# A change to a kernel

A Trainium2 kernel in raw Bass. Each change is traced through the code before it is run; then its result is given, and at the end why.

## The inputs

From the reference program:

~~~python
kernel_name = 'mk_gps_d1_gnn_r8_82fce6'
~~~

The reference program's inputs, by name, type and shape:

~~~text
x: float32 [6250, 256]
src: int32 [106250]
dst: int32 [106250]
edge_attr_16: float32 [106250, 16]
L0_gnn_W1: float32 [256, 256]
L0_gnn_att_src1: float32 [8, 32]
L0_gnn_att_dst1: float32 [8, 32]
L0_gnn_W_e1: float32 [16, 256]
L0_gnn_att_e1: float32 [8, 32]
L0_gnn_b1: float32 [256]
L0_gnn_W2: float32 [256, 256]
L0_gnn_att_src2: float32 [8, 32]
L0_gnn_att_dst2: float32 [8, 32]
L0_gnn_W_e2: float32 [16, 256]
L0_gnn_att_e2: float32 [8, 32]
L0_gnn_b2: float32 [256]
L0_mix_W_qkv: float32 [256, 768]
L0_mix_b_qkv: float32 [768]
L0_mix_W_out: float32 [256, 256]
L0_mix_b_out: float32 [256]
L0_ffn_router_w1: float32 [256, 128]
L0_ffn_router_b1: float32 [128]
L0_ffn_router_w2: float32 [128, 6]
L0_ffn_router_b2: float32 [6]
L0_ffn_expert_w1: float32 [6, 256, 256]
L0_ffn_expert_b1: float32 [6, 256]
L0_ffn_expert_w2: float32 [6, 256, 256]
L0_ffn_expert_b2: float32 [6, 256]
L0_ffn_expert_w3: float32 [6, 256, 256]
L0_ffn_expert_b3: float32 [6, 256]
~~~

## The kernel

This version passes the check below. Parts that the changes do not touch are left out, as marked.

~~~python
from contextlib import ExitStack
import numpy as np
import concourse.bass as bass
from concourse import mybir
F32 = mybir.dt.float32
BF16 = mybir.dt.bfloat16
I32 = mybir.dt.int32
U32 = mybir.dt.uint32
ALU = mybir.AluOpType
ACT = mybir.ActivationFunctionType
AX = mybir.AxisListType
P = 128
N = 6250
# ... lines 14 to 19 left out
NB = 50
NP = NB * P
GT = P // H
NG = -(-E // (P * GT))
# ... lines 24 to 28 left out
WIN = P + 1
BIG = 1e38
# ... lines 31 to 33 left out
CH = 2 * P
# ... lines 35 to 43 left out
def build(nc, x, src_t, dst_t, dst_g, first_row, last_row, edge_b, W1, as1, ad1, We1, ae1, b1, W2, as2, ad2, We2,
          ae2, b2, Wqkv, bqkv, Wout, bout, rw1, rb1, rw2, rb2, ew1, eb1, ew2, eb2, ew3, eb3, out):
    with ExitStack() as top:
# ... lines 47 to 57 left out
        same = sb("same", [P, NG, P + 1], BF16)
# ... lines 59 to 67 left out
        row_iota = sb("row_iota", [P, P])
# ... lines 69 to 85 left out
        slots = nc.dram_tensor("slots", (TT * P, F), F32).ap()
# ... lines 87 to 99 left out
def prepare(nc, sb, pb, sem, v):
    ident, sep, same = v["ident"], v["sep"], v["same"]
    begins, ends_sep, ends_same, fix_rows = v["begins"], v["ends_sep"], v["ends_same"], v["fix_rows"]
    src_sb, rel, islast, first_sb = v["src_sb"], v["rel"], v["islast"], v["first_sb"]
    row_iota, hsel = v["row_iota"], v["hsel"]
    wext, wedge, gbias = v["wext"], v["wedge"], v["gbias"]
    wq, bq, vw, bvw, cst = v["wq"], v["bq"], v["vw"], v["bvw"], v["cst"]
    with ExitStack() as ctx:
        def tmp(name, shape, dt=F32):
            return sb(name, shape, dt, ctx)
# ... lines 110 to 150 left out
        load(first_b[:], v["first_row"].broadcast_to((P, T)))
        load(last_b[:], v["last_row"].broadcast_to((P, T)))
# ... lines 153 to 156 left out
        for k in range(GT):
            load(dg[H * k:H * k + H], v["dst_g"][:, k, :].unsqueeze(0).broadcast_to((H, NG, P)))
        for l in range(2):
            W, a_s, a_d, W_e, a_e = ((v[f"{n}{l + 1}"]) for n in ("W", "as", "ad", "We", "ae"))
            load(wext[:, :, l, 0:F], W.rearrange("(a p) f -> p a f", p=P))
            for j, a in enumerate((a_s, a_d, a_e)):
                load(att[:, 3 * l + j, :], a.rearrange("(a h) c -> a (h c)", a=1).broadcast_to((P, F)))
# ... lines 164 to 169 left out
        load(bq[:], bqkv[:, 0:F].broadcast_to((P, F)))
        load(wv[:], Wqkv[:, 2 * F:3 * F].rearrange("(a p) f -> p a f", p=P))
        load(wo[:], v["Wout"].rearrange("(a p) f -> p a f", p=P))
        load(bo[:], v["bout"].rearrange("(a f) -> a f", a=1).broadcast_to((P, F)))
# ... lines 174 to 184 left out
        def _(pool):
            nc.gpsimd.iota(pcol[:], pattern=[[0, 1]], base=0, channel_multiplier=1).then_inc(s_iota, 1)
            nc.gpsimd.iota(irow[:], pattern=[[1, P]], base=0, channel_multiplier=0).then_inc(s_iota, 1)
            nc.gpsimd.iota(ihead[:].rearrange("p a (h c) -> p a h c", c=C), pattern=[[4, 2], [1, 4], [0, C]],
# ... lines 189 to 194 left out
            nc.gpsimd.tensor_scalar(sep[:], same[:], BIG, -BIG, ALU.mult, ALU.add).then_inc(s_sep, 1)
        @block.vector
        def _(vec):
# ... lines 198 to 202 left out
            nc.vector.tensor_copy(row_iota[:], irow[:])
# ... lines 204 to 207 left out
            nc.vector.tensor_scalar(ident[:], row_iota[:], bitsf[:, 3:4], None, ALU.is_equal)
            nc.vector.tensor_scalar(bmask[:], row_iota[:, 0:H], bitsf[:, 2:3], None, ALU.is_equal)
# ... lines 210 to 214 left out
            nc.vector.memset(same[:, :, 0:1], 0.0)
            nc.vector.memset(same[:, :, P:P + 1], 0.0)
# ... lines 217 to 221 left out
            nc.vector.tensor_tensor(same[:, :, 1:P], dg[:, :, 1:P], dg[:, :, 0:P - 1], ALU.is_equal).then_inc(s_same, 1)
            vec.drain()
            nc.vector.tensor_single_scalar(ends_sep[:], begins[:], -BIG, ALU.mult)
            nc.vector.tensor_scalar(ends_same[:], begins[:], -1.0, 1.0, ALU.mult, ALU.add)
            for l in range(2):
                for j, to in ((0, wext[:, :, l, F:F + H]), (1, wext[:, :, l, F + H:ROW])):
                    nc.vector.tensor_tensor(prod[:], wext[:, :, l, 0:F],
                                            att[:, 3 * l + j, :].unsqueeze(1).broadcast_to((P, 2, F)), ALU.mult)
# ... lines 230 to 232 left out
                nc.vector.tensor_tensor(prod[:, 0, :], we[:, l, :], att[:, 3 * l + 2, :], ALU.mult)
# ... lines 234 to 236 left out
                nc.vector.tensor_tensor(wedge[:, l], we_h[:, l, :].unsqueeze(1).broadcast_to((P, H, H)),
                                        bmask[:].unsqueeze(2).broadcast_to((P, H, H)), ALU.mult)
# ... lines 239 to 241 left out
            nc.vector.tensor_single_scalar(means[:, 0:3], means[:, 0:3], 1.0 / F, ALU.mult)
# ... lines 243 to 246 left out
            for a in range(2):
                nc.vector.tensor_scalar(bvb[:, a, :], ones[:], bv[:, a:a + 1], None, ALU.mult)
# ... lines 249 to 269 left out
def blocks(nc, sb, pb, sem, v):
# ... lines 271 to 273 left out
    with ExitStack() as ctx:
        def tmp(name, shape, dt=F32):
            return sb(name, shape, dt, ctx)
# ... lines 277 to 314 left out
        def run(eng, step):
# ... lines 316 to 323 left out
        def _(sp):
            sp.dma_start(wk[:], v["Wqkv"][:, F:2 * F].rearrange("(a p) f -> p a f", p=P)).then_inc(s["w_in"], 16)
            sp.dma_start(bk[:], v["bqkv"].rearrange("(a f) -> a f", a=1)[:, F:2 * F].broadcast_to((P, F))).then_inc(s["w_in"], 16)
# ... lines 327 to 329 left out
            def fetch(n, q):
                sp.wait_ge(s["xn"], n + 1)
                sp.dma_start(xb[:, q], x[bass.ds(n * CH, CH), :].rearrange("(b p) f -> p b f", p=P)).then_inc(s[f"x{q}"], 16)
# ... lines 333 to 337 left out
        def _(pool):
            nc.gpsimd.iota(inode[:], pattern=[[P, NB]], base=0, channel_multiplier=1).then_inc(s["mask"], 1)
            with pool.Fori(0, NCH) as n:
                pool.wait_ge(s["mv"], n + 1)
                nc.gpsimd.tensor_tensor(rstd[:], epsb[:], cst[:, 0:1].broadcast_to((P, 2)), ALU.pow).then_inc(s["rstd"], 1)
            pool.wait_ge(s["fin"], 1)
            nc.gpsimd.tensor_tensor(inv[:], norm[:], cst[:, 1:2].broadcast_to((P, 2)), ALU.pow).then_inc(s["finp"], 1)
        @block.vector
        def _(vec):
# ... lines 347 to 355 left out
            nc.vector.tensor_single_scalar(kmean[:], kmean[:], 1.0 / F, ALU.mult)
# ... lines 357 to 370 left out
            def normalise(n, u):
# ... lines 372 to 375 left out
                for b in range(2):
                    op = nc.vector.tensor_scalar(xn[:, u, b, 0:F], xb[:, q, b, :], mv[:, b, 0:1], rstd[:, b:b + 1],
                                                 ALU.subtract, ALU.mult)
                op.then_inc(s["xn"], 1)
            def centre(n):
                vec.wait_ge(s["k"], n + 1)
                nc.vector.tensor_tensor(kc[:], ps_k[:].rearrange("p (b f) -> p b f", b=2),
                                        bk[:].unsqueeze(1).broadcast_to((P, 2, F)), ALU.add).then_inc(s["kc"], 1)
            def keys(n, q):
# ... lines 385 to 387 left out
                nc.vector.reciprocal(inv[:], inv[:])
                vec.drain()
                nc.vector.tensor_tensor(inv[:], inv[:], nmask[:, bass.ds(2 * n, 2)], ALU.mult)
                vec.drain()
                vec.wait_ge(s["kx"], n + 1)
                for b in range(2):
                    nc.vector.tensor_scalar(k2r[:, q, b, :], k2[:, b, :], inv[:, b:b + 1], None, ALU.mult)
                vec.drain()
                nc.vector.tensor_tensor(k4[:, q], k2r[:, q], k2r[:, q], ALU.mult).then_inc(s["k2r"], 1)
# ... lines 397 to 406 left out
            run(vec, step)
# ... lines 408 to 415 left out
            nc.vector.reciprocal(inv[:], inv[:])
            vec.drain()
            nc.vector.tensor_single_scalar(inv[:], inv[:], float(N) ** -0.5, ALU.mult)
            vec.drain()
            for a in range(2):
                op = nc.vector.tensor_scalar(kxs[:, a, :], ps_kx[a][:, 0:F + 1], inv[:, a:a + 1], None, ALU.mult)
# ... lines 422 to 429 left out
        def _(act):
# ... lines 431 to 444 left out
            def rows(n, q, h):
# ... lines 446 to 452 left out
                act.dma_start(table[bass.ds(n * CH, CH), :].rearrange("(b p) f -> p b f", p=P), row[:, q]
# ... lines 454 to 464 left out
            run(act, step)
# ... lines 466 to 468 left out
        def _(pe):
# ... lines 470 to 475 left out
                        op = nc.tensor.transpose(turn[:, a * CH + b * P:a * CH + b * P + P], xn[:, u, b, a * P:a * P + P], ident[:])
                op.then_inc(s["turned"], 1)
            def key_products(n):
                pe.wait_ge(s["copied"], n + 1)
                if not isinstance(n, int) or n > 0:
                    pe.wait_ge(s["kc"], n)
                for b in range(2):
                    for a in range(2):
                        op = nc.tensor.matmul(ps_k[:, b * F:b * F + F], xnT[:, a, b * P:b * P + P], wk[:, a, :],
                                              start=(a == 0), stop=(a == 1))
                op.then_inc(s["k"], 1)
            def row_products(n):
                pe.wait_ge(s["rectified"], n + 1)
                if not isinstance(n, int) or n > 0:
                    pe.wait_ge(s["rowc"], n)
                for b in range(2):
                    for a in range(2):
                        op = nc.tensor.matmul(ps_row[b][:, 0:ROW], hT[:, a, b * P:b * P + P], wext[:, a, 0, :],
                                              start=(a == 0), stop=(a == 1))
                op.then_inc(s["row"], 1)
            def sums(n, u, first=False, end=False):
                pe.wait_ge(s["k2r"], n + 2)
                for b in range(2):
                    for a in range(2):
                        nc.tensor.matmul(ps_kx[a][:, 0:F + 1], k2r[:, u % 2, b, a * P:a * P + P], xn[:, u, b, :],
                                         start=first and b == 0, stop=end and b == 1, skip_group_check=True)
                        op = nc.tensor.matmul(ps_kx[a][:, F + 1:F + 2], k4[:, u % 2, b, a * P:a * P + P], ones[:], start=False,
                                              stop=end and b == 1, skip_group_check=True)
                op.then_inc(s["kx"], 1)
            def step(n, u, h, more=True):
                key_products(n)
                if not isinstance(n, int) or n > 0:
                    sums(n - 1, (u + 3) % 4, first=isinstance(n, int) and n == 1)
                if more:
                    turns(n + 1, (u + 1) % 4)
                row_products(n)
            pe.sem_inc(s["kx"], 2)
            pe.sem_inc(s["row"], 1)
            pe.wait_ge(s["setup"], 1)
            turns(0, 0)
            run(pe, step)
            sums(NCH - 1, (NCH - 1) % 4, end=True)
            pe.wait_ge(s["fin"], 2)
            pe.wait_ge(s["rowc"], NCH)
            for b in range(2):
                for a in range(2):
                    nc.tensor.transpose(ps_end[:, b * F + a * P:b * F + a * P + P], kxs[:, a, b * P:b * P + P], ident[:])
            for a in range(2):
                nc.tensor.transpose(ps_k[0:1, a * P:a * P + P], kxs[:, a, F:F + 1], ident[:])
            for b in range(2):
                op = nc.tensor.matmul(ps_row[0][0:1, 0:F], bv2[:, b:b + 1], wvo[:, b, :], start=(b == 0), stop=(b == 1))
            op.then_inc(s["fins"], 1)
            pe.wait_ge(s["fin"], 3)
            for a in range(2):
                for b in range(2):
                    nc.tensor.matmul(turn[:, a * F:a * F + F], kxT[:, b, a * P:a * P + P], vw[:, b, :],
                                     start=(b == 0), stop=False)
                op = nc.tensor.matmul(turn[:, a * F:a * F + F], ksT[:, a * P:a * P + P], bvwk[:], start=False, stop=True)
            op.then_inc(s["fins"], 1)
def edges(nc, sb, pb, sem, v):
    layer = v["layer"]
    ident, acc, sep, same, ends = v["ident"], v["acc"], v["sep"], v["same"], v["ends"]
    parts, src_sb, rel, islast = v["parts"], v["src_sb"], v["rel"], v["islast"]
    first_sb, row_iota, wedge = v["first_sb"], v["row_iota"], v["wedge"]
    table = v["table"][layer]
    with ExitStack() as ctx:
        def tmp(name, shape, dt=F32):
            return sb(f"e{layer}_{name}", shape, dt, ctx)
        idx = tmp("idx", [P, 2, GT], I32)
        rows = [tmp(f"rows{q}", [P, GT, ROW]) for q in range(2)]
        win = tmp("win", [P, 2, GT, H])
        eattr = tmp("eattr", [P, 2, 2, P])
        hot = tmp("hot", [P, 2, GT, WIN])
        hotT = tmp("hotT", [P, 4, P])
        sepg = tmp("sepg", [P, P + 1], BF16)
        al = tmp("al", [P, P])
        lr = tmp("lr", [P, P])
# ... lines 553 to 566 stand in the diff
        s = {n: sem(f"e{layer}_{n}", ctx) for n in names}
        s_on = sem(f"e{layer}_on", ctx)
        ctx.callback(clear_semaphores, nc, [*s.values(), s_on])
        block = ctx.enter_context(nc.Block())
        def plain(eng):
            eng.wait_ge(s_on, 1)
        @block.sync
        def _(sp):
            first = [sp.alloc_register(f"e{layer}_sp{k}") for k in range(GT)]
            def fetch(g, q):
                sp.wait_ge(s["scores"], g + 1)
                plain(sp)
                sp.reg_load(first, first_sb[0:1, bass.ds(g * GT, GT)])
                for k in range(GT):
                    at = sp.snap(first[k], min_val=0, max_val=N)
                    sp.dma_start(win[:, q, k, :], table[bass.ds(at, P), F + H:ROW]).then_inc(s[f"win{q}"], 16)
                sp.dma_start(eattr[:, q], v["edge_b"][:, bass.ds(g * 2, 2), :]).then_inc(s[f"eattr{q}"], 16)
            with sp.Fori(0, NG // 2) as i:
                for q in range(2):
                    fetch(2 * i + q, q)
        @block.gpsimd
        def _(pool):
            pool.sem_inc(s_on, 1)
            def gather(g, q):
                pool.wait_ge(s["idx"], g + 1)
                for k in range(GT):
                    pool.wait_ge(s["msg"], 16 * g + k + 1)
                    pool.nop(nofuse=True)
                    nc.gpsimd.indirect_dma_start(
                        out=rows[q][:, k, :], out_offset=None, in_=table,
                        in_offset=bass.IndirectOffsetOnAxis(ap=idx[:, q, k:k + 1], axis=0)).then_inc(s[f"rows{q}"], 16)
            with pool.Fori(0, NG // 2) as i:
                for q in range(2):
# ... lines 600 to 612 stand in the diff
                if k == 0:
                    vec.wait_ge(s["probT"], g + 1)
                vec.wait_ge(s["sum"], 16 * g + 16 + k - 3)
                nc.vector.tensor_tensor(
                    msg[:, k % 4, :].rearrange("p (h c) -> p h c", c=C),
                    rows[q][:, k, 0:F].rearrange("p (h c) -> p h c", c=C),
                    ps_pr[q][:, H * k:H * k + H].unsqueeze(2).broadcast_to((P, H, C)), ALU.mult).then_inc(s["msg"], 1)
            def indices(g, q):
                nc.vector.tensor_copy(idx[:, q, :], src_sb[:, bass.ds(g * GT, GT)]).then_inc(s["idx"], 1)
            def leaky(g, q, i, more=True):
                vec.wait_ge(s[f"rows{q}"], 256 * i + 256)
                if more:
                    indices(g + 2, q)
                vec.wait_ge(s["scores"], g + 3)
                plain(vec)
                nc.vector.tensor_tensor(al[:].rearrange("p (k h) -> p k h", h=H),
                                        ps_al[:, 0:P].rearrange("p (k h) -> p k h", h=H), rows[q][:, :, F:F + H], ALU.add)
                vec.drain()
                nc.vector.scalar_tensor_tensor(lr[:], al[:], 0.2, al[:], ALU.mult, ALU.max).then_inc(s["leaky"], 1)
            def highest(g):
                nc.vector.tensor_copy(sepg[:], sep[:, bass.ds(g, 1), :].rearrange("p a b -> p (a b)"))
                vec.drain()
                vec.wait_ge(s["turned"], g + 1)
                nc.vector.tensor_tensor_scan(peak[:], sepg[:, 0:P], ps_al[:, P:2 * P], -BIG, ALU.add, ALU.max)
                vec.drain()
            def less_highest(g):
                nc.vector.tensor_tensor_scan(seg[:, ::-1], sepg[:, 1:P + 1][:, ::-1], peak[:, ::-1], -BIG, ALU.add, ALU.max)
# ... lines 640 to 671 stand in the diff
                        highest(n)
# ... lines 673 to 704 stand in the diff
            step(NG - 2, 0, NG // 2 - 1, ahead=False)
            step(NG - 1, 1, NG // 2 - 1, softmax=False, ahead=False)
        @block.scalar
        def _(act):
            first = [act.alloc_register(f"e{layer}_act{k}") for k in range(GT)]
# ... lines 710 to 718 stand in the diff
                plain(act)
                nc.scalar.activation(acc[:, :, bass.ds(at[k], P)], ps_sum[k % 4][:, :, 0:P], ACT.Copy).then_inc(s["window"], 1)
                nc.scalar.activation(parts[:, bass.ds(g * GT + k, 1)].rearrange("p t a b -> p (t a) b"),
                                     ps_sum[k % 4][:, :, 0:P + 1:P], ACT.Copy).then_inc(s["taken"], 1)
            def step(g, q, softmax=True, ahead=True):
                act.reg_load(first, first_sb[0:1, bass.ds(g * GT, GT)])
                at = [act.snap(first[k], min_val=0, max_val=N) for k in range(GT)]
                for k in range(GT):
                    window(g, k, at)
# ... lines 728 to 734 stand in the diff
            act.sem_inc(s["taken"], 4)
# ... lines 736 to 742 stand in the diff
                step(2 * i, 0)
                step(2 * i + 1, 1)
            step(NG - 2, 0, ahead=False)
            step(NG - 1, 1, softmax=False, ahead=False)
        @block.tensor
        def _(pe):
            def turn_hot(g, q, r):
                pe.wait_ge(s["hot"], 4 * g + r + 1)
                for k in range(4):
                    op = nc.tensor.transpose(ps_hot[:, k * P:k * P + P], hot[:, q, 4 * r + k, 0:P], ident[:])
                op.then_inc(s["hotT"], 1)
            def scores(g, q, r, i):
                if r == 0:
                    if not isinstance(g, int) or g > 0:
                        pe.wait_ge(s["less"], g)
                    pe.wait_ge(s[f"win{q}"], 256 * i + 256)
                    pe.wait_ge(s[f"eattr{q}"], 16 * i + 16)
                    for a in range(2):
                        nc.tensor.matmul(ps_al[:, 64 * a:64 * a + 64], eattr[:, q, a, :],
                                         wedge[:, layer].rearrange("p b h -> p (b h)"), start=(a == 0), stop=False,
                                         skip_group_check=True)
                pe.wait_ge(s["hotTc"], 4 * g + r + 1)
                for k in range(4):
                    m = H * (4 * r + k)
                    op = nc.tensor.matmul(ps_al[:, m:m + H], hotT[:, k, :], win[:, q, 4 * r + k, :], start=False,
                                          stop=(r == 3 and k == 3), skip_group_check=True)
                if r == 3:
                    op.then_inc(s["scores"], 1)
            def turn_alpha(g):
                pe.wait_ge(s["leaky"], g + 1)
                nc.tensor.transpose(ps_al[:, P:2 * P], lr[:], ident[:]).then_inc(s["turned"], 1)
            def turn_prob(g, q):
                pe.wait_ge(s["prob"], g + 1)
                nc.tensor.transpose(ps_pr[q][:, 0:P], prob[:], ident[:]).then_inc(s["probT"], 1)
            def total(g, q, k):
                pe.wait_ge(s["msg"], 16 * g + 32 + k + 1)
                pe.wait_ge(s["taken"], 16 * g + k + 1)
                for a in range(2):
                    op = nc.tensor.matmul(ps_sum[k % 4][:, a, 0:WIN], msg[:, k % 4, a * P:a * P + P], hot[:, q, k, :],
                                          start=(a == 0), stop=True, skip_group_check=True)
                op.then_inc(s["sum"], 1)
            def step(g, q, i, softmax=True, ahead=True):
                n, p, m, j = g + 1, 1 - q, g + 2, i + 1
                for k in range(GT):
                    total(g, q, k)
                    if softmax and k == 1:
                        turn_hot(n, p, 3)
                    if softmax and k == 2:
                        scores(n, p, 3, None)
                    if softmax and k == 6:
                        turn_alpha(n)
                    if ahead and k in (9, 10, 15):
                        scores(m, q, {9: 0, 10: 1, 15: 2}[k], j)
                    if ahead and k in (5, 9, 14):
                        turn_hot(m, q, {5: 0, 9: 1, 14: 2}[k])
                    if softmax and k == 13:
                        turn_prob(n, p)
            def ahead_of_all(g, rounds):
                for r in range(rounds):
                    turn_hot(g, g, r)
                    scores(g, g, r, 0)
            pe.sem_inc(s["sum"], 16)
            pe.sem_inc(s["scores"], 2)
            ahead_of_all(0, 4)
            turn_alpha(0)
            turn_prob(0, 0)
            ahead_of_all(1, 3)
            with pe.Fori(0, NG // 2 - 1) as i:
                step(2 * i, 0, i)
                step(2 * i + 1, 1, i)
            step(NG - 2, 0, NG // 2 - 1, ahead=False)
            step(NG - 1, 1, NG // 2 - 1, softmax=False, ahead=False)
def join(nc, sb, pb, sem, v):
    layer, acc, ends, parts = v["layer"], v["acc"], v["ends"], v["parts"]
    ident, hsel, wext, gbias, fix_rows = v["ident"], v["hsel"], v["wext"], v["gbias"], v["fix_rows"]
    begins, sep, same = v["begins"], v["ends_sep"], v["ends_same"]
# ... lines 819 to 822 left out
    with ExitStack() as ctx:
        def tmp(name, shape, dt=F32):
            return sb(f"j{layer}_{name}", shape, dt, ctx)
# ... lines 826 to 829 left out
        ex, weight = fwd, mx
# ... lines 831 to 838 left out
        ps = [pb(f"j{layer}_{q}", [P, 512], ctx) for q in range(4)]
        ps_row = [[pb(f"j{layer}_row{q}{k}", [P, 512], ctx) for k in range(2)] for q in range(2)]
        names = ("pick", "picked", "less", "ex", "weight", "inv", "spread", "taken", "total", "hT", "row", "rowc",
# ... lines 842 to 846 left out
        def _(sp):
            def store(n, q):
                sp.wait_ge(s["rowc"], n + 3)
                sp.dma_start(result[bass.ds(n * CH, CH), :].rearrange("(b p) f -> p b f", p=P), row[:, q]
# ... lines 851 to 867 left out
        def _(pe):
            def pick(what, f):
# ... lines 870 to 872 left out
                for k in range(4):
                    m = H * (4 * f + k)
                    op = nc.tensor.matmul(ps[f][0:H, 2 * NG * k:2 * NG * k + 2 * NG], ident[:, m:m + H], ends[:, :, :, what],
                                          start=True, stop=True, skip_group_check=True)
                op.then_inc(s["pick"], 1)
            def spread(of, half, f, bank):
                nc.tensor.matmul(ps[bank][:, 0:Q], hsel[0:H, half, :], of[:, f * Q:f * Q + Q], start=True, stop=True
# ... lines 880 to 932 left out
        def _(act):
            def entries(t):
                return t.rearrange("p (g f k e) -> p f k g e", g=NG, f=4, k=4)
            def picked(what, f):
                act.wait_ge(s["pick"], 4 * what + f + 1)
                nc.scalar.activation(entries((mx, sm)[what][:])[:, f],
                                     ps[f][0:H, 0:Q].rearrange("p (k g e) -> p k g e", k=4, e=2), ACT.Copy
                                     ).then_inc(s["picked"], 1)
            def biased(n, q):
                act.wait_ge(s["row"], n + 1)
                act.wait_ge(s["on"], 1)
                for h in range(2):
                    op = nc.scalar.activation(hT[:, q, h, :], acc[:, h, bass.ds(n * CH, CH)], FUNC,
# ... lines 946 to 966 left out
            act.wait_ge(s["less"], 1)
            nc.scalar.activation(ex[:], top[:], ACT.Exp).then_inc(s["ex"], 1)
# ... lines 969 to 981 left out
        def _(vec):
            vec.wait_ge(s["picked"], 4)
            nc.vector.tensor_tensor_scan(fwd[:], sep[0:H, 0:L], mx[:], -BIG, ALU.add, ALU.max)
            vec.drain()
            nc.vector.tensor_tensor_scan(top[:, ::-1], sep[0:H, 1:L + 1][:, ::-1], fwd[:, ::-1], -BIG, ALU.add, ALU.max)
            vec.drain()
            nc.vector.tensor_tensor(top[:], mx[:], top[:], ALU.subtract).then_inc(s["less"], 1)
            vec.wait_ge(s["picked"], 8)
            vec.wait_ge(s["ex"], 1)
            nc.vector.tensor_tensor(weight[:], ex[:], sm[:], ALU.mult)
            vec.drain()
            nc.vector.tensor_tensor(weight[:, 1:L:2], weight[:, 1:L:2], begins[0:H, 1:L:2], ALU.mult).then_inc(s["weight"], 1)
            vec.wait_ge(s["weight"], 1)
            nc.vector.tensor_tensor_scan(fwd[:], same[0:H, 0:L], weight[:], 0.0, ALU.mult, ALU.add)
            vec.drain()
            nc.vector.tensor_tensor_scan(top[:, ::-1], sep[0:H, 1:L + 1][:, ::-1], fwd[:, ::-1], -BIG, ALU.add, ALU.max)
# ... lines 998 to 1000 left out
            nc.vector.reciprocal(inv[:], inv[:]).then_inc(s["inv"], 1)
            for half in range(2):
                for f in range(4):
                    vec.wait_ge(s["spread"], 4 * half + f + 1)
                    nc.vector.tensor_tensor(
                        a[:, f * Q:f * Q + Q].rearrange("p (t e) -> p t e", e=2),
                        ps[f][:, 0:Q].rearrange("p (t e) -> p t e", e=2),
                        parts[:, f * Q // 2:f * Q // 2 + Q // 2, half, :], ALU.mult).then_inc(s["taken"], 1)
                vec.drain()
                nc.vector.tensor_tensor_scan(b[:], same[:, 0:L], a[:], 0.0, ALU.mult, ALU.add)
                vec.drain()
                nc.vector.tensor_tensor(b[:], b[:], begins[:, 1:L + 1], ALU.mult)
                vec.drain()
                nc.vector.tensor_tensor_scan(a[:, ::-1], same[:, 1:L + 1][:, ::-1], b[:, ::-1], 0.0, ALU.mult, ALU.add)
# ... lines 1015 to 1017 left out
            for half in range(2):
                for f in range(2):
                    vec.wait_ge(s["spread"], 8 + 2 * half + f + 1)
                    op = nc.vector.tensor_tensor(total[:, half, f * Q:f * Q + Q], total[:, half, f * Q:f * Q + Q],
                                                 ps[2 * half + f][:, 0:Q], ALU.mult)
# ... lines 1023 to 1033 left out
def front(nc, sb, pb, sem, v):
# ... lines 1035 to 1037 left out
    with ExitStack() as ctx:
        def tmp(name, shape, dt=F32):
            return sb("f_" + name, shape, dt, ctx)
# ... lines 1041 to 1072 left out
        later += [(eb3[:], v["eb3"].rearrange("(a e) f -> a e f", a=1).broadcast_to((P, NEXP, F)))]
        small = [(rw1[:], v["rw1"].rearrange("(a p) f -> p a f", p=P)),
                 (rb1[:], v["rb1"].rearrange("(p b) -> p b", b=1)), (rw2[:], v["rw2"]),
                 (rb2[:], v["rb2"].rearrange("(a f) -> a f", a=1).broadcast_to((P, NEXP)))]
# ... lines 1077 to 1079 left out
        for j in range(TT // 12):
            later.append((slots[j * 12 * P:(j + 1) * 12 * P, :].rearrange("(b p) f -> p b f", p=P),
                           zero[:].unsqueeze(1).broadcast_to((P, 12, F))))
        @block.sync
        def _(sp):
            def step(n, i, k):
# ... lines 1086 to 1089 left out
                if there(n + 2):
                    q, at = (k + 2) % 2, (n + 2) * CH
                    sp.wait_ge(s["base"], n + 3)
                    sp.dma_start(xb[:, q], x[bass.ds(at, CH), :].rearrange("(b p) f -> p b f", p=P)).then_inc(s[f"x{q}"], 16)
                    sp.dma_start(cb[:, q], conv[bass.ds(at, CH), :].rearrange("(b p) f -> p b f", p=P)).then_inc(s[f"c{q}"], 16)
                if there(n - 1):
                    sp.wait_ge(s["x2"], n)
                    sp.dma_start(x2_out[bass.ds((n - 1) * CH, CH), :].rearrange("(b p) f -> p b f", p=P), x2[:, (k - 1) % 4]
# ... lines 1098 to 1104 left out
        def _(pool):
            nc.gpsimd.memset(zero[:], 0.0).then_inc(s["zero"], 1)
            def step(n, i, k):
                m, q, u = n + 2, (k + 2) % 2, (k + 2) % 4
                if there(m):
                    pool.wait_ge(s["eps"], m + 1)
                    nc.gpsimd.tensor_tensor(rstd[:, 0], eps[:, 0], cst[:, 0:1].broadcast_to((P, 2)), ALU.pow).then_inc(s["rstd"], 1)
                if there(n + 1):
                    pool.wait_ge(s["qss"], n + 2)
                    nc.gpsimd.tensor_tensor(qs[:, 4:6], qs[:, 2:4], cst[:, 1:2].broadcast_to((P, 2)), ALU.pow).then_inc(s["qsr"], 1)
                if there(m):
# ... lines 1116 to 1125 left out
                    nc.gpsimd.tensor_tensor(x2[:, u], x2[:, u], bvw[:].unsqueeze(1).broadcast_to((P, 2, F)), ALU.add
                                            ).then_inc(s["base"], 1)
                if there(n):
                    pool.wait_ge(s["eps2"], n + 1)
                    nc.gpsimd.tensor_tensor(rstd[:, 1], eps[:, 1], cst[:, 0:1].broadcast_to((P, 2)), ALU.pow).then_inc(s["rstd2"], 1)
            run_chunks(pool, step)
        @block.vector
        def _(vec):
# ... lines 1134 to 1141 left out
            def centred(src, to, w, done):
                for b in range(2):
                    op = nc.vector.tensor_scalar(to[:, b, :], src[:, b, :], mv[:, w, b, 0:1], rstd[:, w, b:b + 1],
                                                 ALU.subtract, ALU.mult)
                op.then_inc(s[done], 1)
            def step(n, i, k):
# ... lines 1148 to 1153 left out
                if there(n + 1):
                    vec.wait_ge(s["q"], n + 2)
                    nc.vector.tensor_tensor(qc[:], ps_q[:].rearrange("p (b f) -> p b f", b=2),
                                            bq[:].unsqueeze(1).broadcast_to((P, 2, F)), ALU.add).then_inc(s["qc"], 1)
                if there(n - 2):
                    vec.wait_ge(s["lg"], n - 1)
                    nc.vector.tensor_tensor(logits[:, bass.ds(2 * n - 4, 2), :],
                                            ps_r[:, CH:CH + 2 * NEXP].rearrange("p (b e) -> p b e", b=2),
                                            rb2[:].unsqueeze(1).broadcast_to((P, 2, NEXP)), ALU.add).then_inc(s["lgc"], 1)
# ... lines 1163 to 1171 left out
                if there(n + 1):
# ... lines 1173 to 1175 left out
                    nc.vector.reciprocal(qs[:, 6:8], qs[:, 0:2])
                    vec.drain()
                    vec.wait_ge(s["qsr"], n + 2)
                    nc.vector.tensor_tensor(qs[:, 4:6], qs[:, 4:6], qs[:, 6:8], ALU.mult)
# ... lines 1180 to 1182 left out
                    nc.vector.reciprocal(qs[:, 4:6], qs[:, 4:6])
                    vec.drain()
                    nc.vector.tensor_tensor(qs[:, 4:6], qs[:, 4:6], qs[:, 6:8], ALU.mult)
                    vec.drain()
                    for b in range(2):
                        op = nc.vector.tensor_scalar(q2[:, b, :], q2[:, b, :], qs[:, 4 + b:5 + b], None, ALU.mult)
# ... lines 1189 to 1200 left out
        def _(act):
            def turned(ps, to, wait, at, done):
                act.wait_ge(s[wait], at)
                nc.scalar.activation(to, ps[:].rearrange("p (a m) -> p a m", a=2), ACT.Copy).then_inc(s[done], 1)
            def step(n, i, k):
# ... lines 1206 to 1221 left out
                if there(n - 1):
                    turned(ps_y, yT[:], "yt", n, "ytc")
                    nc.scalar.activation(yn_all[:, bass.ds(2 * n - 2, 2), :], yn[:, (k - 1) % 2], ACT.Copy).then_inc(s["kept"], 1)
# ... lines 1225 to 1231 left out
        def _(pe):
            def turn(of, ps, done):
                for a in range(2):
                    for b in range(2):
                        op = nc.tensor.transpose(ps[:, a * CH + b * P:a * CH + b * P + P], of[:, b, a * P:a * P + P], ident[:])
# ... lines 1237 to 1290 left out
def dispatch(nc, sb, pb, sem, v):
    row_iota, logits, yn_all, slots = (v[k] for k in ("row_iota", "logits", "yn_all", "slots"))
    weight, place, owner = v["weight"], v["place"], v["owner"]
    with ExitStack() as ctx:
        def tmp(name, shape, dt=F32):
            return sb("d_" + name, shape, dt, ctx)
        top = tmp("top", [P, NB, 8])
        prob = tmp("prob", [P, NB, 8])
# ... lines 1299 to 1303 left out
        both = tmp("both", [P, NB, NEXP])
# ... lines 1305 to 1322 left out
        s_iota, s_less, s_ex, s_gap, s_e, s_both, s_ps, s_place, s_put = (
            sem("d_" + n, ctx) for n in ("iota", "less", "ex", "gap", "e", "both", "ps", "place", "put"))
        block = ctx.enter_context(nc.Block())
        @block.gpsimd
        def _(pool):
            nc.gpsimd.iota(pcol[:], pattern=[[0, 1]], base=0, channel_multiplier=1).then_inc(s_iota, 1)
            nc.gpsimd.iota(it[:], pattern=[[1, TT + 4]], base=0, channel_multiplier=0).then_inc(s_iota, 1)
# ... lines 1330 to 1337 left out
        def _(act):
            act.wait_ge(s_less, 1)
            nc.scalar.activation(prob[:, :, 0:NEXP], logits[:], ACT.Exp).then_inc(s_ex, 1)
            act.wait_ge(s_gap, 1)
            nc.scalar.activation(a2[:], a1[:], ACT.Exp).then_inc(s_e, 1)
# ... lines 1343 to 1349 left out
        def _(vec):
            nc.vector.memset(prob[:, :, NEXP:8], -1.0)
# ... lines 1352 to 1355 left out
            nc.vector.tensor_tensor(logits[:], logits[:], a1[:].unsqueeze(2).broadcast_to((P, NB, NEXP)), ALU.subtract
# ... lines 1357 to 1361 left out
            nc.vector.tensor_scalar(below[:], row_iota[:], pcolf[:], None, ALU.is_gt)
            vec.wait_ge(s_ex, 1)
            nc.vector.tensor_reduce(a1[:], prob[:, :, 0:NEXP], AX.X, ALU.add)
            vec.drain()
            nc.vector.reciprocal(a1[:], a1[:])
            vec.drain()
            nc.vector.tensor_tensor(prob[:, :, 0:NEXP], prob[:, :, 0:NEXP], a1[:].unsqueeze(2).broadcast_to((P, NB, NEXP)),
                                    ALU.mult)
            vec.drain()
            for b in range(NB):
                nc.vector.max(top[:, b, :], prob[:, b, :])
            vec.drain()
            for b in range(NB):
                nc.vector.max_index(at8[:, b, :], top[:, b, :], prob[:, b, :])
# ... lines 1376 to 1379 left out
            for j in range(2):
                nc.vector.tensor_tensor(sel[:, j], row_iota[:, 0:NEXP].unsqueeze(1).broadcast_to((P, NB, NEXP)),
                                        atf[:, :, j:j + 1].broadcast_to((P, NB, NEXP)), ALU.is_equal)
# ... lines 1383 to 1387 left out
            nc.vector.reciprocal(weight[:, :, 0], a1[:])
            vec.drain()
            nc.vector.tensor_tensor(weight[:, :, 1], weight[:, :, 0], a2[:], ALU.mult)
            vec.wait_ge(s_ps, 1)
            blocks_of = ps_block[:, 0:NB * NEXP].rearrange("p (b e) -> p b e", e=NEXP)
            for e in range(NEXP):
                nc.vector.tensor_tensor_scan(upto[:, e, :], onb[:], blocks_of[:, :, e], 0.0, ALU.mult, ALU.add)
# ... lines 1395 to 1403 left out
            nc.vector.tensor_tensor_scan(ends[:], onb[:, 0:NEXP], tilesf[:], 0.0, ALU.mult, ALU.add)
            vec.drain()
            nc.vector.tensor_tensor(tilesf[:], ends[:], tilesf[:], ALU.subtract)
            nc.vector.tensor_tensor(past[:], itf[:].unsqueeze(2).broadcast_to((P, TT + 4, NEXP - 1)),
                                    ends[:, 0:NEXP - 1].unsqueeze(1).broadcast_to((P, TT + 4, NEXP - 1)), ALU.is_ge)
            vec.drain()
            nc.vector.tensor_reduce(ownf[:], past[:], AX.X, ALU.add)
            nc.vector.tensor_single_scalar(tilesf[:], tilesf[:], float(P), ALU.mult)
# ... lines 1412 to 1416 left out
            nc.vector.tensor_tensor(pos[:], pos[:], tilesf[:].unsqueeze(1).broadcast_to((P, NB, NEXP)), ALU.add)
            vec.drain()
            for j in range(2):
                nc.vector.tensor_tensor(pick[:], sel[:, j], pos[:], ALU.mult)
# ... lines 1421 to 1424 left out
def experts(nc, sb, pb, sem, v):
    ident, slots, made, owner = v["ident"], v["slots"], v["made"], v["owner"]
    ew, eb, eb3 = v["ew"], v["eb"], v["eb3b"]
    with ExitStack() as ctx:
        def tmp(name, shape, dt=F32):
            return sb("x_" + name, shape, dt, ctx)
# ... lines 1431 to 1444 left out
        def _(sp):
            def load(t, k):
                sp.wait_ge(s["yt"], t + 1)
                sp.dma_start(y[:, k, :], slots[bass.ds(t * P, P), :]).then_inc(s[f"y{k}"], 16)
            def store(t, k):
                sp.wait_ge(s["oc"], t + 3)
                sp.dma_start(made[bass.ds(t * P, P), :], res[:, k, :]).then_inc(s[f"out{k}"], 16)
# ... lines 1452 to 1465 left out
        def _(act):
# ... lines 1467 to 1469 left out
            with act.Fori(0, TT // 4) as i:
                act.reg_load(regs, owner[0:1, bass.ds(4 * i, 4)])
                for k in range(4):
# ... lines 1473 to 1481 left out
                    for a in range(2):
                        op = nc.scalar.activation(h1[:, a, :], ps_1[q][:, a * P:a * P + P], ACT.Relu,
                                                  bias=eb[:, 0, bass.ds(e, 1), a:a + 1].rearrange("p e a -> p (e a)"))
                    op.then_inc(s["h1c"], 1)
        @block.vector
        def _(vec):
            regs = [vec.alloc_register(f"x_vec{k}") for k in range(6)]
            def weights(k, e):
                nc.vector.tensor_copy(w[:, k % 2].rearrange("p m a f -> p m (a f)"),
                                      ew[:, 0:2, bass.ds(e, 1)].rearrange("p m e a f -> p m (e a f)")).then_inc(s["w"], 1)
            def four(i, first):
                vec.reg_load(regs, owner[0:1, bass.ds(4 * i, 6)])
# ... lines 1494 to 1498 left out
                for k in range(4):
# ... lines 1500 to 1504 left out
                    for a in range(2):
                        op = nc.vector.tensor_scalar(h2[:, a, :], ps_2[q][:, a * P:a * P + P],
                                                     eb[:, 1, bass.ds(e, 1), a:a + 1].rearrange("p e a -> p (e a)"), 0.0,
# ... lines 1508 to 1514 left out
                    nc.vector.tensor_tensor(res[:, k, :], ps_3[q][:, 0:F], eb3[:, bass.ds(e, 1), :].rearrange("p e f -> p (e f)"),
# ... lines 1516 to 1522 left out
        def _(pe):
# ... lines 1524 to 1530 left out
            def products(k, m, ps, of, done):
                for a in range(2):
                    for h in range(2):
                        op = nc.tensor.matmul(ps[k % 2][:, a * P:a * P + P], w[:, k % 2, m, h, a * P:a * P + P],
# ... lines 1535 to 1545 left out
            def third(t, k, e):
# ... lines 1547 to 1549 left out
                for h in range(2):
                    op = nc.tensor.matmul(ps_3[k % 2][:, 0:F], h2[:, h, :],
                                          ew[:, 2, bass.ds(e, 1), h, :].rearrange("p e f -> p (e f)"), start=(h == 0), stop=(h == 1))
                op.then_inc(s["o"], 1)
            def four(i, begin=False, end=False):
                pe.reg_load(regs, owner[0:1, bass.ds(4 * i, 4)])
# ... lines 1556 to 1576 left out
def combine(nc, sb, pb, sem, v):
    made, x2_out, weight, place, out = v["made"], v["x2_out"], v["weight"], v["place"], v["out"]
    BL = 5
    with ExitStack() as ctx:
# ... lines 1581 to 1587 left out
        def _(sp):
            def group(n, q, i):
                if not isinstance(i, int):
                    sp.wait_ge(s[f"out{q}"], 16 * i)
                sp.dma_start(x2[:, q], x2_out[bass.ds(n * BL * P, BL * P), :].rearrange("(b p) f -> p b f", p=P)
                             ).then_inc(s[f"x{q}"], 16)
            def store(n, q):
                sp.wait_ge(s["sum"], n + 3)
                sp.dma_start(out[bass.ds(n * BL * P, BL * P), :].rearrange("(b p) f -> p b f", p=P), x2[:, q]
# ... lines 1597 to 1608 left out
        def _(pool):
            with pool.Fori(0, NB // BL // 2) as i:
                for q in range(2):
                    n = 2 * i + q
                    pool.wait_ge(s["sum"], n + 1)
                    nc.gpsimd.tensor_copy(idx[:, q], place[:, bass.ds(n * BL, BL), :]).then_inc(s["idx"], 1)
# ... lines 1615 to 1622 left out
        def _(vec):
            vec.sem_inc(s["sum"], 2)
            with vec.Fori(0, NB // BL // 2) as i:
                for q in range(2):
# ... lines 1627 to 1629 left out
                    nc.vector.tensor_copy(w[:, q], weight[:, bass.ds(n * BL, BL), :])
                    vec.drain()
                    for j in range(2):
                        for b in range(BL):
                            op = nc.vector.scalar_tensor_tensor(x2[:, q, b, :], r[q][:, b, j, :], w[:, q, b, j:j + 1],
                                                                x2[:, q, b, :], ALU.mult, ALU.add)
# ... lines 1636 to 1674 left out
~~~

## The check

Each version is built for the chip and then run in the instruction-level simulator with its race detector on. The run must end, and the outputs must be finite and agree with the reference within bounds. A version can fail by a data race, a semaphore race, a deadlock, NaN or inf, wrong values, a read of memory that it has not written, or a refusal by the build. The simulator fills memory that was never written with NaN and refuses most reads of bytes that still belong to an earlier tile.

## Change 1, to the kernel above

~~~diff
--- before.py
+++ after.py
@@ -553,14 +553,13 @@
         peak = tmp("peak", [P, P])
         seg = tmp("seg", [P, P])
         less = tmp("less", [P, P])
-        ex = tmp("ex", [P, P])
-        run = tmp("run", [P, P])
         tot = tmp("tot", [P, P])
         prob = tmp("prob", [P, P])
         msg = tmp("msg", [P, 4, F])
         ps_al = pb(f"e{layer}_ps_al", [P, 512], ctx)
         ps_pr = [pb(f"e{layer}_ps_pr{q}", [P, 512], ctx) for q in range(2)]
         ps_hot = pb(f"e{layer}_ps_hot", [P, 512], ctx)
+        ex, run, iota = ([ps[:, P * c:P * c + P] for ps in ps_pr] for c in (1, 2, 3))
         ps_sum = [pb(f"e{layer}_ps_sum{q}", [P, 2, F], ctx) for q in range(4)]
         names = ("idx", "rows0", "rows1", "win0", "win1", "eattr0", "eattr1", "hot", "hotT", "hotTc",
                  "scores", "leaky", "turned", "less", "ex", "prob", "probT", "msg", "sum", "window", "taken")
@@ -600,13 +599,13 @@
                     gather(2 * i + q, q)
         @block.vector
         def _(vec):
-            def one_hots(g, q, r):
+            def one_hots(g, q, r, at):
                 if not isinstance(g, int) or g > 1:
                     vec.wait_ge(s["sum"], 16 * g + 4 * r - 12)
                 plain(vec)
                 nc.vector.tensor_copy(hot[:, q, 4 * r:4 * r + 4, P:P + 1],
                                       islast[:, bass.ds(g * GT + 4 * r, 4)].unsqueeze(2))
-                nc.vector.tensor_tensor(hot[:, q, 4 * r:4 * r + 4, 0:P], row_iota[:].unsqueeze(1).broadcast_to((P, 4, P)),
+                nc.vector.tensor_tensor(hot[:, q, 4 * r:4 * r + 4, 0:P], iota[at].unsqueeze(1).broadcast_to((P, 4, P)),
                                         rel[:, bass.ds(g * GT + 4 * r, 4)].unsqueeze(2).broadcast_to((P, 4, P)),
                                         ALU.is_equal).then_inc(s["hot"], 1)
             def message(g, q, k):
@@ -640,32 +639,32 @@
                 vec.drain()
                 nc.vector.tensor_tensor(less[:], ps_al[:, P:2 * P], seg[:], ALU.subtract).then_inc(s["less"], 1)
                 nc.vector.tensor_copy(ends[:, bass.ds(g, 1), :, 0:1].rearrange("p a b c -> p (a b c)"), seg[:, 0:P:P - 1])
-            def running(g):
+            def running(g, q):
                 vec.wait_ge(s["ex"], g + 2)
-                nc.vector.tensor_tensor_scan(run[:], same[:, bass.ds(g, 1), 0:P].rearrange("p a b -> p (a b)"), ex[:],
+                nc.vector.tensor_tensor_scan(run[q], same[:, bass.ds(g, 1), 0:P].rearrange("p a b -> p (a b)"), ex[q],
                                              0.0, ALU.mult, ALU.add)
                 vec.drain()
-            def whole(g):
-                nc.vector.tensor_tensor_scan(tot[:, ::-1], sepg[:, 1:P + 1][:, ::-1], run[:, ::-1], -BIG, ALU.add, ALU.max)
+            def whole(g, q):
+                nc.vector.tensor_tensor_scan(tot[:, ::-1], sepg[:, 1:P + 1][:, ::-1], run[q][:, ::-1], -BIG, ALU.add, ALU.max)
                 vec.drain()
                 nc.vector.tensor_copy(ends[:, bass.ds(g, 1), :, 1:2].rearrange("p a b c -> p (a b c)"), tot[:, 0:P:P - 1])
-                nc.vector.tensor_single_scalar(run[:], tot[:], 1e-16, ALU.add)
-                vec.drain()
-            def inverse():
-                nc.vector.reciprocal(seg[:], run[:])
-                vec.drain()
-            def probability(g):
+                nc.vector.tensor_single_scalar(run[q], tot[:], 1e-16, ALU.add)
+                vec.drain()
+            def inverse(q):
+                nc.vector.reciprocal(seg[:], run[q])
+                vec.drain()
+            def probability(g, q):
                 if not isinstance(g, int) or g > 0:
                     vec.wait_ge(s["probT"], g)
-                nc.vector.tensor_tensor(prob[:], ex[:], seg[:], ALU.mult).then_inc(s["prob"], 1)
+                nc.vector.tensor_tensor(prob[:], ex[q], seg[:], ALU.mult).then_inc(s["prob"], 1)
             def step(g, q, i, softmax=True, ahead=True):
                 n, p = g + 1, 1 - q
                 for k in range(GT):
                     message(g, q, k)
                     if softmax and k == 1:
-                        one_hots(n, p, 3)
+                        one_hots(n, p, 3, q)
                     if ahead and k == 5:
-                        one_hots(g + 2, q, 0)
+                        one_hots(g + 2, q, 0, q)
                     if softmax and k == 6:
                         leaky(n, p, i if p == 1 else i + 1, more=ahead)
                     if softmax and k == 7:
@@ -673,32 +672,35 @@
                     if softmax and k == 8:
                         less_highest(n)
                     if ahead and k == 9:
-                        one_hots(g + 2, q, 1)
+                        one_hots(g + 2, q, 1, q)
                     if softmax and k == 10:
-                        running(n)
+                        running(n, p)
                     if softmax and k == 11:
-                        whole(n)
+                        whole(n, p)
                     if softmax and k == 12:
-                        inverse()
+                        inverse(p)
                     if softmax and k == 13:
-                        probability(n)
+                        probability(n, p)
                     if ahead and k == 14:
-                        one_hots(g + 2, q, 2)
+                        one_hots(g + 2, q, 2, q)
             vec.sem_inc(s["msg"], 32)
             vec.wait_ge(s_on, 1)
+            for q in range(2):
+                nc.vector.tensor_copy(iota[q], row_iota[:])
+            vec.drain()
             indices(0, 0)
             indices(1, 1)
             for r in range(4):
-                one_hots(0, 0, r)
+                one_hots(0, 0, r, 0)
             for r in range(3):
-                one_hots(1, 1, r)
+                one_hots(1, 1, r, 1)
             leaky(0, 0, 0)
             highest(0)
             less_highest(0)
-            running(0)
-            whole(0)
-            inverse()
-            probability(0)
+            running(0, 0)
+            whole(0, 0)
+            inverse(0)
+            probability(0, 0)
             with vec.Fori(0, NG // 2 - 1) as i:
                 step(2 * i, 0, i)
                 step(2 * i + 1, 1, i)
@@ -710,9 +712,9 @@
             def hot_copy(g, r):
                 act.wait_ge(s["hotT"], 4 * g + r + 1)
                 nc.scalar.activation(hotT[:], ps_hot[:].rearrange("p (k e) -> p k e", k=4), ACT.Copy).then_inc(s["hotTc"], 1)
-            def exps(g):
+            def exps(g, q):
                 act.wait_ge(s["less"], g + 1)
-                nc.scalar.activation(ex[:], less[:], ACT.Exp).then_inc(s["ex"], 1)
+                nc.scalar.activation(ex[q], less[:], ACT.Exp).then_inc(s["ex"], 1)
             def window(g, k, at):
                 act.wait_ge(s["window"], 16 * g + k + 1)
                 act.wait_ge(s["sum"], 16 * g + 16 + k + 1)
@@ -728,7 +730,7 @@
                     if softmax and k == 1:
                         hot_copy(g + 1, 3)
                     if softmax and k == 8:
-                        exps(g + 1)
+                        exps(g + 1, 1 - q)
                     if ahead and k in (5, 9, 14):
                         hot_copy(g + 2, {5: 0, 9: 1, 14: 2}[k])
             act.sem_inc(s["window"], 1)
@@ -736,7 +738,7 @@
             act.sem_inc(s["ex"], 1)
             for r in range(4):
                 hot_copy(0, r)
-            exps(0)
+            exps(0, 0)
             for r in range(3):
                 hot_copy(1, r)
             with act.Fori(0, NG // 2 - 1) as i:
~~~

### Trace

1. Hunks in order.
 - Allocation: SBUF `ex` and `run` go. `ex`, `run` and `iota` become lists over `ps_pr`: columns 128:256, 256:384 and 384:512 of the two banks.
 - `one_hots` takes `at` and reads `iota[at]` instead of `row_iota`.
 - `running`, `whole`, `inverse` and `probability` take a bank index.
 - `step` passes `q` to `one_hots` and `p` to the softmax parts.
 - The vector prologue gains two copies of `row_iota` into `iota[q]` and a drain. Calls for group 0 use bank 0; the hots of group 1 use bank 1.
 - Scalar: `exps(g, q)` writes `ex[q]`, called with `1 - q` in `step` and 0 at the start.

 No semaphore, count or wait changes.

2. Space and layout. `ps_pr[q]` is [P, 512] fp32, so 2048 bytes, one bank. `0:P` holds the turned probability; the three new slices end at exactly 512. No bank is added: `ps_al`, two `ps_pr`, `ps_hot` and four `ps_sum` of 2*256*4 = 2048 bytes make eight. SBUF shrinks. The outer generator runs c = 1, 2, 3 and yields three lists of two, so the unpacking is right and each element is an access pattern. `run[q][:, ::-1]` reverses a pattern just as `sepg[:, 1:P + 1][:, ::-1]` does. Layout is sound.

3. Does any Vector instruction now take two PSUM tensors? The Trainium skill's PSUM page says that the second would read as zeros.
 - `running`: `same` in SBUF, `ex[q]` in PSUM.
 - `whole`: `sepg` in SBUF, `run[q]` in PSUM, output `tot` in SBUF.
 - `inverse`: `run[q]` alone.
 - `probability`: `ex[q]` in PSUM, `seg` in SBUF.
 - - `one_hots`: `iota[at]` in PSUM, `rel` in SBUF, as before.
 - `less_highest` and `message` are unchanged, with one PSUM input each.

 At most one everywhere. All PSUM writes by Vector and Scalar are fp32, 4 bytes each, and GpSimd touches none of these names. Every operand is legal.

4. Who writes each byte first? `iota[0]` and `iota[1]` are written after `vec.wait_ge(s_on, 1)`, then `vec.drain()`, ahead of the first `one_hots(0, 0, 0, 0)`. `ex[0]` is written by `exps(0, 0)` and `run[0]` by `running(0, 0)`. For group 1, `step(0, 0)` calls `running(1, 1)`, and Scalar's `step(0, 0)` calls `exps(1, 1)`: same bank. For group 2, both use 1 - 1 = 0. For the last, NG-1, `step(NG - 2, 0, ...)` gives bank 1 on both engines. `message(NG-1, 1, k)` reads `ps_pr[1]`, where `turn_prob(n, p)` wrote. The indices agree on every trip.

5. Does `iota`, written once by Vector, survive the transposes into its bank? `turn_prob` writes `ps_pr[q][:, 0:P]`. Should it clear bits over the bank, the PSUM page states that only bits are cleared and unwritten bytes keep their data, readable by Vector. `ps_hot` already depends on this: four transposes into one bank, then one read of all 512 columns. The data is kept, and nothing accumulates in `ps_pr`, so the bits play no further part. `exps` writes columns 128:256 and `run` is 256:384; none reaches 384.

6. Now bank collisions, which the PSUM page counts by bank × quadrant even for disjoint columns. First Scalar against Vector, group n, bank p, during Vector's `step(g, q)`. `exps(n, p)` waits `s["less"]` ≥ n+1. That increment comes from the subtract in `less_highest(n)` at k = 8. Which Vector accesses to bank p are nearby?
 - Before it: `message(g-1, p, 15)` and the `one_hots` with `at = p` of the previous step. They are earlier in Vector's order, with the drains in `leaky` and `highest` between, so they have completed.
 - After it: the copy of `seg` into `ends`, `message(g, q, 9)` and `one_hots(g + 2, q, 1, q)`, `message(g, q, 10)`: all bank q. Then `running(n, p)` waits `s["ex"]` ≥ n+2.

 With `act.sem_inc(s["ex"], 1)`, that value needs n+1 real exps, which includes exps(n). The window is empty of bank p on Vector.

7. The prologue of the same question. For group 0, bank 0 is read by `one_hots(0, 0, r, 0)` before `leaky(0, 0, 0)`. After `less` = 1 only the `ends` copy stands before `running(0, 0)`, whose wait is `ex` ≥ 2 = 1 + 1. Bank 1 is read by `one_hots(1, 1, r, 1)` before `leaky`; `exps(1, 1)` needs `less` ≥ 2, at k = 8 of step 0. At k = 1 of step 0, `one_hots(1, 1, 3, 0)` reads bank 0, not bank 1. Both windows hold.

8. Tensor against Vector, bank p. `turn_prob(n, p)` waits `prob` ≥ n+1, raised on completion of `probability(n, p)`, the last Vector access to bank p in that step. What follows on Vector: `message(g, q, 14)`, `one_hots(g + 2, q, 2, q)`, `message(g, q, 15)`, all bank q. Then `step(n, p)` opens with `message(n, p, 0)`, which has `vec.wait_ge(s["probT"], n + 1)`, met by that transpose's completion. `one_hots(n+1, q, 3, p)` at k = 1 of that step follows this wait. With numbers: n = 1, bank 1: prob = 2, transpose, probT = 2, then message(1, 1, 0). For n = 0: `turn_prob(0, 0)` waits prob ≥ 1; after `probability(0, 0)` the next Vector instruction is `message(0, 0, 0)`, waiting probT ≥ 1. This is where choosing `at` by the step's `q` matters: choosing by the hot's own group would put a read of bank p at k = 1, though even that is before `less`.

9. Tensor against Scalar. `turn_prob(n, p)` after `prob` implies `running(n)` saw `ex`, so exps(n) is complete. The next write, `exps(n + 2, p)`, needs `less` n+3, produced after Vector waited probT ≥ n+1. Scalar's other PSUM reads are `ps_hot` and `ps_sum`. No pair is left unordered.

10. Same-engine hazards on Vector. `running` writes `run[q]` and drains before `whole` reads it. `whole` drains before `single_scalar` overwrites `run[q]`, then drains before `inverse`. `inverse` drains before `probability` reads `seg`. Removing single `ex` also removes no wait: `less` still orders reuse, and the two banks loosen it. `prob` keeps its `probT` ≥ g wait.

11. Can a wait now be missed? No wait or increment moved; the two copies come after `sem_inc(s["msg"], 32)` and `s_on`, and wait for nothing else, so no cycle is added. Between the layers, `iota` is rewritten by each call of `edges`, so the reuse of the banks by `join` is harmless. The body of the callback and parts of the start of the next stage are left out; the change adds no new bank there.

12. Values: `iota` is an fp32 copy of whole numbers 0..127, exact for `is_equal`; `ex`, `run` keep fp32. The riskiest new access is Scalar's write `ex[p]` into a bank that Vector also reads for messages and one-hots. It is closed by `vec.wait_ge(s["ex"], g + 2)` together with all in-between reads going to bank q; the transpose side is closed by `vec.wait_ge(s["probT"], g + 1)`. No fault was found, so the forecast is a pass, with a small remainder for an unseen builder rule.

Verdict before the run: it passes the check (chance of passing: 90 in 100).

### Result

The version passed the check. It also gave the right result on a Trainium2 chip.

## Why change 1 passed

A near version failed with a data race:

~~~text
PsumBankConflict: PSUM bank conflict (core 0): PE WRITE(e0_ps_al) and the earlier Activation WRITE(e0_ps_al) both use PSUM bank 0, partitions 0-31, and nothing orders them: the earlier instruction is Activation instruction #235 and engine PE is only synchronized with Activation instructions through #227.
Prior Instruction I-2806 : ACT Activation wait:S[e0_less]>=R[Activation_tmp_2740] out=[dt.float32@e0_ps_al_set+256:[[512, 128], [1, 128]]] in=[dt.float32@e0_less_set:[[128, 128], [1, 128]], 0, 1, 0] func=ActivationFunctionType.Exp  update:S[e0_ex]++1
[cut]
~~~

From that version to this one (the hunks that bear on the fault; 4 others are left out):

~~~diff
--- before.py
+++ after.py
@@ -561,6 +560,5 @@
         ps_pr = [pb(f"e{layer}_ps_pr{q}", [P, 512], ctx) for q in range(2)]
         ps_hot = pb(f"e{layer}_ps_hot", [P, 512], ctx)
-        ex = ps_al[:, 2 * P:3 * P]
-        iota = ps_pr[0][:, 2 * P:3 * P]
+        ex, run, iota = ([ps[:, P * c:P * c + P] for ps in ps_pr] for c in (1, 2, 3))
         ps_sum = [pb(f"e{layer}_ps_sum{q}", [P, 2, F], ctx) for q in range(4)]
         names = ("idx", "rows0", "rows1", "win0", "win1", "eattr0", "eattr1", "hot", "hotT", "hotTc",
@@ -608,5 +606,5 @@
                 nc.vector.tensor_copy(hot[:, q, 4 * r:4 * r + 4, P:P + 1],
                                       islast[:, bass.ds(g * GT + 4 * r, 4)].unsqueeze(2))
-                nc.vector.tensor_tensor(hot[:, q, 4 * r:4 * r + 4, 0:P], iota.unsqueeze(1).broadcast_to((P, 4, P)),
+                nc.vector.tensor_tensor(hot[:, q, 4 * r:4 * r + 4, 0:P], iota[at].unsqueeze(1).broadcast_to((P, 4, P)),
                                         rel[:, bass.ds(g * GT + 4 * r, 4)].unsqueeze(2).broadcast_to((P, 4, P)),
                                         ALU.is_equal).then_inc(s["hot"], 1)
@@ -675,32 +673,33 @@
                         less_highest(n)
                     if ahead and k == 9:
-                        one_hots(g + 2, q, 1)
+                        one_hots(g + 2, q, 1, q)
                     if softmax and k == 10:
-                        running(n)
+                        running(n, p)
                     if softmax and k == 11:
-                        whole(n)
+                        whole(n, p)
                     if softmax and k == 12:
-                        inverse()
+                        inverse(p)
                     if softmax and k == 13:
-                        probability(n)
+                        probability(n, p)
                     if ahead and k == 14:
-                        one_hots(g + 2, q, 2)
+                        one_hots(g + 2, q, 2, q)
             vec.sem_inc(s["msg"], 32)
             vec.wait_ge(s_on, 1)
-            nc.vector.tensor_copy(iota, row_iota[:])
+            for q in range(2):
+                nc.vector.tensor_copy(iota[q], row_iota[:])
             vec.drain()
             indices(0, 0)
             indices(1, 1)
             for r in range(4):
-                one_hots(0, 0, r)
+                one_hots(0, 0, r, 0)
             for r in range(3):
-                one_hots(1, 1, r)
+                one_hots(1, 1, r, 1)
             leaky(0, 0, 0)
             highest(0)
             less_highest(0)
-            running(0)
-            whole(0)
-            inverse()
-            probability(0)
+            running(0, 0)
+            whole(0, 0)
+            inverse(0)
+            probability(0, 0)
             with vec.Fori(0, NG // 2 - 1) as i:
                 step(2 * i, 0, i)
@@ -714,7 +713,7 @@
                 act.wait_ge(s["hotT"], 4 * g + r + 1)
                 nc.scalar.activation(hotT[:], ps_hot[:].rearrange("p (k e) -> p k e", k=4), ACT.Copy).then_inc(s["hotTc"], 1)
-            def exps(g):
+            def exps(g, q):
                 act.wait_ge(s["less"], g + 1)
-                nc.scalar.activation(ex, less[:], ACT.Exp).then_inc(s["ex"], 1)
+                nc.scalar.activation(ex[q], less[:], ACT.Exp).then_inc(s["ex"], 1)
             def window(g, k, at):
                 act.wait_ge(s["window"], 16 * g + k + 1)
@@ -732,5 +731,5 @@
                         hot_copy(g + 1, 3)
                     if softmax and k == 8:
-                        exps(g + 1)
+                        exps(g + 1, 1 - q)
                     if ahead and k in (5, 9, 14):
                         hot_copy(g + 2, {5: 0, 9: 1, 14: 2}[k])
@@ -740,5 +739,5 @@
             for r in range(4):
                 hot_copy(0, r)
-            exps(0)
+            exps(0, 0)
             for r in range(3):
                 hot_copy(1, r)
~~~

The riskiest point is Scalar's `nc.scalar.activation(ex[q], less[:], ACT.Exp)`, a write into a PSUM bank that other engines also use. The PSUM skill page and the message both count a conflict by bank and quadrant, even at disjoint columns.

In the near version `ex = ps_al[:, 2 * P:3 * P]`. At k = 9, Tensor's `scores(m, q, 0, j)` waits for `s["less"]` to reach m = n + 1. `exps(n)` waits for the same value, and nothing orders the two. The message names that Activation write at `e0_ps_al_set+256`. Its PE partner is likely the first `scores` matmul.

Here `ex` lies in `ps_pr[p]`, whose only Tensor write is `turn_prob(n, p)`. That waits for `s["prob"]`, raised after `running(n, p)` passed `vec.wait_ge(s["ex"], g + 2)`. Between `less` and that wait, Vector reads only bank q.

The near version likely held a second conflict (not run to a message). Its single `iota` in `ps_pr[0]` is read by the one-hots at k = 14, while `turn_prob(n, 0)` may be writing that bank. `one_hots(g + 2, q, 2, q)` now reads bank q, and `message(n, p, 0)` first waits for `probT`.

The trace in hindsight. The forecast was right. Steps 6, 8 and 9 decided it, by pairing Scalar, Vector and Tensor on each `ps_pr` bank; their semaphore values recount correctly.

Step 8 says the choice of `at` "matters", but the alternative it tests is ordered as well. The alternative that likely breaks is one fixed bank: the read at k = 14 could then meet `turn_prob(n, 0)`. No step tested that or the `ps_al` placement.

Step 3 rests on left-out lines for `rel`, and step 11 for the boundary between stages. The result settles those doubts, and the builder-rule doubt of step 12, for this version.

To carry over. When an SBUF temporary moves into spare columns of a PSUM bank, pair every access to that whole bank by each other engine, and find the wait that orders each pair. Two engines released by the same semaphore value are not ordered with each other.
